# A change to a kernel

A Trainium2 kernel in raw Bass. Each change is traced through the code before it is run; then its result is given, and at the end why.

## The inputs

From the reference program:

~~~python
kernel_name = 'mk_adaln_ffn_d1_seqx_r4_d3d012'
_drawn_inputs = setup_inputs
def setup_inputs(seed: int=0):
    np.random.seed(seed)
    _w = jnp.asarray
    def _rec_inputs():
        import jax
        import jax.numpy as jnp
        _rk = jax.random.key(seed)
        x = -1.394e-06 + 0.9999 * jax.random.normal(jax.random.fold_in(_rk, 1), (4, 512, 512), jnp.float32)
        _lenS = 512 - jax.random.randint(jax.random.fold_in(_rk, 7), (4,), 0, max(1, 512 // 4) + 1, jnp.int32)
        _lenS2 = 512 - jax.random.randint(jax.random.fold_in(_rk, 8), (4,), 0, max(1, 512 // 4) + 1, jnp.int32)
        cond_2048 = -0.00499425 + 1.0058 * jax.random.normal(jax.random.fold_in(_rk, 11), (4, 512), jnp.float32)
        return (x, cond_2048)
    x, cond_2048 = _rec_inputs()
    def _L0_cond_setup():
        import jax, jax.numpy as jnp
        import numpy as np
        B, T, D = (16, 128, 512)
        key = jax.random.key(seed)
        k0, k1, k2, k3 = jax.random.split(key, 4)
        scale = 1.0 / np.sqrt(D)
        return {'initial_state': jax.random.normal(k0, (B, D), jnp.float32), 'inputs': jax.random.normal(k1, (B, T, D), jnp.float32), 'W_ih': jax.random.normal(k2, (D, 3 * D), jnp.float32) * scale, 'W_hh': jax.random.normal(k3, (D, 3 * D), jnp.float32) * scale, 'b_ih': jnp.zeros((3 * D,), jnp.float32), 'b_hh': jnp.zeros((3 * D,), jnp.float32)}
    _L0_cond_all = _L0_cond_setup()
    _L0_cond_in = {k: v for k, v in _L0_cond_all.items() if k in ('W_ih', 'W_hh', 'b_ih', 'b_hh')}
    del _L0_cond_all
    def _L0_ffn_setup():
        import jax, jax.numpy as jnp
        import numpy as np
        B, T, D, E, H = (4, 512, 512, 4, 2048)
        TOPK = 2
        CAPACITY_FACTOR = 1
        key = jax.random.key(seed)
        k0, k1, k2, k3 = jax.random.split(key, 4)
        x = jax.random.normal(k0, (B, T, D), dtype=jnp.float32)
        Wg = jax.random.normal(k1, (D, E), dtype=jnp.float32) * 0.02
        bg = jnp.zeros((E,), dtype=jnp.float32)
        W1 = jax.random.normal(k2, (E, D, H), dtype=jnp.float32) * (1.0 / np.sqrt(D))
        W2 = jax.random.normal(k3, (E, H, D), dtype=jnp.float32) * (1.0 / np.sqrt(H))
        return {'x': x, 'Wg': Wg, 'bg': bg, 'W1': W1, 'W2': W2}
    _L0_ffn_all = _L0_ffn_setup()
    _L0_ffn_in = {k: v for k, v in _L0_ffn_all.items() if k in ('Wg', 'bg', 'W1', 'W2')}
    del _L0_ffn_all
    return {'x': x, 'cond_2048': cond_2048, 'L0_cond_W_ih': _L0_cond_in['W_ih'], 'L0_cond_W_hh': _L0_cond_in['W_hh'], 'L0_cond_b_ih': _L0_cond_in['b_ih'], 'L0_cond_b_hh': _L0_cond_in['b_hh'], 'L0_ffn_Wg': _L0_ffn_in['Wg'], 'L0_ffn_bg': _L0_ffn_in['bg'], 'L0_ffn_W1': _L0_ffn_in['W1'], 'L0_ffn_W2': _L0_ffn_in['W2']}
def setup_inputs(seed=0):
    import zlib
    import numpy as np
    out = dict(_drawn_inputs(seed))
    spreads = {'L0_cond_b_ih': (0.0, 0.1), 'L0_cond_b_hh': (0.0, 0.1), 'L0_ffn_bg': (0.0, 0.1)}
    factors = {'cond_2048': 3.948}
    for name, (base, spread) in spreads.items():
        noise = np.random.default_rng([zlib.crc32(name.encode()), seed]).standard_normal(out[name].shape)
        drawn = base * np.exp(spread * noise) if base else spread * noise
        out[name] = jnp.asarray(drawn.astype(out[name].dtype))
    for name, factor in factors.items():
        out[name] = (out[name] * factor).astype(out[name].dtype)
    return out
~~~

## The kernel

This version passes the check below. Parts that the changes do not touch are left out, as marked.

~~~python
from contextlib import ExitStack
import numpy as np
import concourse.bass as bass
from concourse import mybir
ALU = mybir.AluOpType
ACT = mybir.ActivationFunctionType
AX = mybir.AxisListType
RMAX = bass.bass_isa.ReduceOp.max
F32 = mybir.dt.float32
F16 = mybir.dt.float16
BF16 = mybir.dt.bfloat16
I32 = mybir.dt.int32
P = 128
SEG = 16
BURN = 8
ROUGH = 20
FILLED = 24
# ... lines 18 to 24 stand in the diff
    NB, T, D = x.shape
    N = NB * T
    E, _, H = w1.shape
    CAP = N // E
    L = T // SEG
    COLS = NB * SEG
    KD = D // P
    KH = H // P
    NT = N // P
    NG = CAP // P
    ROW = D + E
    GCOLS = 512
# ... lines 37 to 42 stand in the diff
            return ctx.enter_context(nc.sbuf_tensor(name, shape, dt))
        def sem(name):
            return ctx.enter_context(nc.semaphore(name))
        ps = ctx.enter_context(nc.psum_tensor("ps", [P, 8, 512], F32))
# ... lines 47 to 50 left out
        gi = big[:, :].rearrange("p (n j g c) -> p n j g c", n=NC_, j=KD, g=3)
        CHUNK_GI = 3 * KD * GCOLS
        gi_rz = big[:, :].bitcast(F16).rearrange("p (n j q) -> p n j q", n=NC_, j=KD)[:, :, :, 0:4 * GCOLS].rearrange(
# ... lines 54 to 71 left out
        CHUNKS, CHUNK = 4, WM // 4
        whh_parts = wa[:, 0:KD * 3 * D].bitcast(F16).rearrange("p (k i m) -> p k i m", k=KD, i=2)
# ... lines 74 to 89 left out
        rz = gru_tmp(2 * KD * COLS).rearrange("p (j g c) -> p j g c", j=KD, g=2)
        rn = gru_tmp(KD * COLS).rearrange("p (j c) -> p j c", j=KD)
# ... lines 92 to 97 stand in the diff
        ocand_s = ocand[:, :, :].rearrange("p j (b s) -> p j b s", s=SEG)
        halves = sb("halves", [P, 2, KD, 2, COLS], F16)
        halves_s = halves[:, :, :, :, :].rearrange("p d k i (b s) -> p d k i b s", s=SEG)
        diag = sb("diag", [P, 2, P], BF16)
# ... lines 102 to 108 left out
        before = sb("before", [P, P], BF16)
# ... lines 110 to 112 left out
        bhh = sb("bhh", [P, 12])
        bsum = sb("bsum", [P, 12])
# ... lines 115 to 128 stand in the diff
        un_y = sb("un_y", [P, 1])
        un_gates = sb("un_gates", [P, 1])
        gates_scale = sb("gates_scale", [P, 1])
        bhn_s = sb("bhn_s", [P, KD])
        neg_scale = sb("neg_scale", [P, 1])
# ... lines 134 to 154 left out
        idx_out = sb("idx_out", [P, NG], I32)
        p_out = sb("p_out", [P, NG])
# ... lines 157 to 165 stand in the diff
            gathered tok_turned tokT_ready ffn1_mm hid_ready ffn2_mm y_ready scattered latched w_peak w_peak_all w_scaled w_high w_low prep hid_made hid_high y_scaled tok_high
            tables sp_waited pool_waited dve_waited pe_waited act_waited pool_consts""".split()
        S = {name: sem(name) for name in names}
# ... lines 169 to 171 left out
        S["x_loaded"] = [sem(f"x_loaded_{n}") for n in range(NC_)]
# ... lines 173 to 175 left out
        w_src = {W1: w1.rearrange("e (c p) h -> e p c h", p=P),
                 W2: w2.rearrange("e (c k p) d -> e p c k d", p=P, c=CHUNKS)}
        rows_dst = hs_rows.rearrange("(c n v) d -> v c n d", v=2, c=COLS)
        ROWS_B = 4
        HIGH, LOW = 0, 1
# ... lines 181 to 206 stand in the diff
            return KD * (i - ROUGH)
        MADE_ROUND, STEPS_ROUND = KD * (L + 1), KD * L
        FIRST = BURN + L
        MADE_F, LOWS_F, STEPS_F = made(FIRST), lows(FIRST), KD * FIRST
        @block.sync
        def _(sp):
            sp.dma_start(x_first, x_t[:, CHUNK_ORDER[0], :, :]).then_inc(S["x_loaded"][0], 16)
# ... lines 214 to 216 left out
            sp.dma_start(xT[:, 1, :, :], x_t[:, CHUNK_ORDER[1], :, :]).then_inc(S["x_loaded"][1], 16)
# ... lines 218 to 224 left out
            def load(which, e, fetched):
                for c in range(CHUNKS):
# ... lines 227 to 230 left out
                    src = w_src[which][bass.ds(e, 1), :, c]
                    if which == W1:
                        src = src.rearrange("o p h -> (o p) h")
                    else:
                        src = src.rearrange("o p k d -> (o p) k d")
# ... lines 236 to 245 left out
            with sp.Fori(1, E) as e:
                load(W1, e, 2 * e)
                load(W2, e, 2 * e + 1)
            sp.wait_ge(S["out_init"], 16)
            sp.wait_ge(S["rows_stored"], 32 * (NT // ROWS_B))
            sp.wait_ge(S["scattered"], 16 * NG * E)
# ... lines 252 to 261 stand in the diff
                if m % 4 == 0:
                    pe.wait_ge(S["wih_loaded"][m // 4], 16)
                for k in range(KD):
                    mm = pe.matmul(ps[:, 4 + m % 4, :], wih_sb[:, k, m * P:(m + 1) * P], x_first[:, k, :],
                                   start=(k == 0), stop=(k == KD - 1))
                mm.then_inc(S["gi_mm"], 1)
            def fill(first, last):
                for n in range(first, last):
                    q = n // GI_MMS
                    tile, left = 12 + n // (KD * 3), n % (KD * 3)
                    k, product = divmod(left, 3)
                    w, t = PRODUCTS[product]
                    m = TILES[tile][1]
                    if left == 0:
                        if n % GI_MMS == 0:
                            pe.wait_ge(S["wih_split"], KD)
                            pe.wait_ge(S["x_split"], KD * (q + 1))
                        bank_free(tile)
                    mm = pe.matmul(ps[:, 4 + tile % 4, :], wih_parts[:, w, k, m * P:(m + 1) * P],
# ... lines 281 to 342 stand in the diff
                gates_rough(i % 2, i)
            pe.wait_ge(S["whh_ready"], WHH_PIECES)
            for i in range(ROUGH, FIRST + L):
                if i < FILLED:
                    fill(FILL_STEP * i, FILL_STEP * i + FILL_STEP)
                if i == ROUGH:
                    pe.wait_ge(S["gi_low"], 8 * 3)
# ... lines 350 to 357 stand in the diff
                        for u in range(2):
                            done = KD * STEPS_C * c + 4 * u
                            gates(u, c, bass.ds(2 * COLS * i + u * COLS, COLS), base + 8 * i + done,
                                  low_base + 8 * i + done, steps + 8 * i + done)
            def any_apart(count):
                pe.wait_ge(S["worst_ready"], count)
                pe.matmul(ps[0:1, 4, 0:1], worst[:, 2:3], ones[:, 0:1], start=True, stop=True).then_inc(S["worst_mm"], 1)
            any_apart(1)
            pe.wait_ge(S["flag_ready"], 1)
            pe.sem_inc(S["pe_waited"], 1)
# ... lines 368 to 381 left out
            for n in range(NT):
# ... lines 383 to 385 left out
                for k in range(KD):
                    mm = pe.matmul(turn_ps[:, n % 4, k // 2, k % 2, :], states_of(n, k), turn[:, k, :], start=True, stop=True)
                mm.then_inc(S["turned"], 1)
            with pe.Fori(0, SEARCH_PASSES) as i:
                pe.wait_ge(S["above_ready"], i + 1)
                for n in range(NT):
                    mm = pe.matmul(ps[:, 6, 0:E * NCAND], onesb[:, :], above[:, n, :, :].rearrange("p e c -> p (e c)"),
# ... lines 393 to 425 left out
            def expert(e, last):
# ... lines 427 to 439 left out
                for g in range(NG):
                    if g >= 2:
                        pe.wait_ge(S["y_ready"], NG * e + g - 1)
                    for k in range(KH):
                        if g == 0:
                            pe.wait_ge(S["hid_ready"], KH * e + k + 1)
                        for n, (w, h) in enumerate(PRODUCTS):
                            mm = pe.matmul(ps[:, 2 + g % 2, :], hid[:, h, k, g * P:(g + 1) * P], w2p[:, w, k, :],
# ... lines 448 to 457 left out
        def _(act):
# ... lines 459 to 464 left out
            act.activation(worst[:, 3:4], ones[:, 0:1], ACT.Sigmoid).then_inc(S["tables"], 1)
            act.wait_ge(S["tables"], 1)
            act.wait_ge(S["bias_ready"], 1)
            def wih_high(k):
                act.activation(wih_parts[:, HIGH, k, :], wih_sb[:, k, :], ACT.Copy,
                               scale=scale[:, WIH:WIH + 1]).then_inc(S["wih_high"], 1)
            def whh_high(k):
                act.activation(whh_parts[:, k, HIGH, :], whh_sb[:, k, :], ACT.Copy,
                               scale=scale[:, WHH:WHH + 1]).then_inc(S["whh_high"], 1)
            def x_high(q, k):
                if q > 0 and k == 0:
# ... lines 476 to 500 stand in the diff
            wih_high(0)
            wih_high(1)
            first_tile(4)
# ... lines 504 to 509 left out
            act.wait_ge(S["gates_known"], 1)
            whh_high(0)
            first_tile(7)
            whh_high(1)
            whh_high(2)
            first_tile(8)
# ... lines 516 to 548 stand in the diff
                    continue
                for t in range(12 + 3 * i // 2, 12 + 3 * (i + 1) // 2):
# ... lines 551 to 558 left out
            act.sem_inc(S["act_waited"], 1)
# ... lines 560 to 606 left out
        def _(pool):
# ... lines 608 to 619 left out
            pool.affine_select(out=columns[0:COLS], in_=columns[0:COLS], compare_op=ALU.is_ge, fill=1.0, base=0,
                               pattern=[[0, 2], [-1, COLS]], channel_multiplier=1).then_inc(S["consts_pool"], 1)
# ... lines 622 to 631 left out
            pool.memset(earlier[:, :, :], 0.0).then_inc(S["pool_consts"], 1)
            pool.wait_ge(S["pool_consts"], 6)
# ... lines 634 to 640 stand in the diff
            pool.partition_all_reduce(peak_all[:, X1:X1 + 1], peak[:, X1:X1 + 1], P, RMAX).then_inc(S["peak_known"], 1)
            pool.wait_ge(S["consts_dve"], 1)
# ... lines 643 to 649 stand in the diff
                def low_part(j):
                    pool.wait_ge(S["state_done"], base + (j + 1 - KD * (ROUGH - 1)))
# ... lines 652 to 662 stand in the diff
                    return lambda j: halves[:, i % 2, j, HIGH, :]
                if i < FIRST:
# ... lines 665 to 721 left out
        def _(dve):
# ... lines 723 to 727 left out
            dve.memset(halves[:, 0, :, :, :], 0.0).then_inc(S["high_ready"], KD)
            dve.sem_inc(S["rn_done"], KD)
# ... lines 730 to 734 left out
            dve.wait_ge(S["steps_made"], 1)
            dve.wait_ge(S["small_loaded"], 16 * 5)
# ... lines 737 to 742 stand in the diff
                ins.then_inc(S["chain"], 1)
                dve.wait_ge(S["chain"], link_n[0])
            def pow2(cols):
# ... lines 746 to 755 left out
            for g in range(3):
                dve.wait_ge(S["wih_loaded"][g], 16)
                dve.tensor_reduce(chunk_peak[:, g:g + 1], wih_sb[:, :, g * D:(g + 1) * D], AX.XY, ALU.max,
                                  apply_absolute_value=True).then_inc(S["chain"], 1)
# ... lines 760 to 765 left out
            link(dve.tensor_reduce(peak[:, X0:X0 + 1], xT[:, 1, :, :], AX.XY, ALU.max, apply_absolute_value=True))
            dve.tensor_tensor(peak[:, X0:X0 + 1], peak[:, X0:X0 + 1], chunk_peak[:, 3:4], ALU.max)
            link(dve.tensor_reduce(peak[:, WIH:WIH + 1], chunk_peak[:, 0:3], AX.X, ALU.max))
# ... lines 769 to 785 stand in the diff
                dve.wait_ge(S["wih_high"], k + 1)
                dve.scalar_tensor_tensor(wih_parts[:, LOW, k, :], wih_sb[:, k, :], scale[:, WIH:WIH + 1],
                                         wih_parts[:, HIGH, k, :], ALU.mult, ALU.subtract).then_inc(S["wih_split"], 1)
            def x_low(qk):
                q, k = qk
                dve.wait_ge(S["x_high"], KD * q + k + 1)
                dve.scalar_tensor_tensor(x_parts[:, q, LOW, k, :], xT[:, q + 1, k, :],
                                         scale[:, X0 + min(q, 1):X0 + min(q, 1) + 1],
                                         x_parts[:, q, HIGH, k, :], ALU.mult, ALU.subtract).then_inc(S["x_split"], 1)
            for k in range(KD):
                dve.wait_ge(S["whh_loaded"][k], 16)
                ins = dve.tensor_reduce(chunk_peak[:, k:k + 1], whh_sb[:, k, :], AX.X, ALU.max, apply_absolute_value=True)
                if k < KD - 1:
# ... lines 799 to 804 left out
            dve.sem_inc(S["peak_ready"], 1)
            wih_low(KD - 1)
            rz_low(6)
            dve.wait_ge(S["peak_known"], 2)
# ... lines 809 to 814 left out
            dve.sem_inc(S["gates_known"], 1)
# ... lines 816 to 818 left out
            for n in range(2, NC_):
                dve.wait_ge(S["x_loaded"][n], 16)
            link(dve.tensor_reduce(peak[:, X1:X1 + 1], hx[:, 2 * KD * GCOLS:KD * N], AX.X, ALU.max,
# ... lines 822 to 828 stand in the diff
            for q in range(2):
                ins = dve.tensor_scalar(diag[:, q, :], ident[:, :], un_gi[:, q:q + 1], 1.0 / GI_TO, ALU.mult, ALU.mult)
            link(ins)
            dve.sem_inc(S["diag_ready"], 1)
            dve.sem_inc(S["gi_known"], 1)
            def whh_low(n):
                k, g = divmod(n, 3)
                cols = slice(g * D, (g + 1) * D)
                dve.wait_ge(S["whh_high"], k + 1)
                dve.scalar_tensor_tensor(whh_parts[:, k, LOW, cols], whh_sb[:, k, cols], scale[:, WHH:WHH + 1],
                                         whh_parts[:, k, HIGH, cols], ALU.mult, ALU.subtract).then_inc(S["whh_ready"], 1)
            def step(gi_n, after, src, base, low, moved=False, between=()):
                dst = 1 - src
                if moved:
                    old = lambda a, j: a[:, j, :, 0:SEG - 1]
                    ocand_, zh_ = ocand_s, zh_s
                    high_of = lambda j: halves_s[:, dst, j, HIGH, :, 1:SEG]
                else:
                    old = lambda a, j: a[:, j, :]
# ... lines 848 to 854 stand in the diff
                    dve.wait_ge(S["rn_done"], base + (KD + j + 1))
# ... lines 856 to 871 stand in the diff
                                               scale[:, STATE:STATE + 1], None, ALU.mult))
                    link(dve.tensor_scalar(halves_s[:, dst, :, HIGH, :, 0:1], h0[:, :, :].unsqueeze(3),
                                           scale[:, STATE:STATE + 1], None, ALU.mult))
# ... lines 875 to 889 stand in the diff
                for n, (f, j) in enumerate(exact if low else rough):
                    f(j)
# ... lines 892 to 898 stand in the diff
                    ins = dve.tensor_copy(starts(k), ends(k))
                ins.then_inc(S["start_saved"], 1)
                dve.wait_ge(S["start_saved"], 3 * count + 1)
                dve.tensor_copy(halves[:, 0, :, HIGH, :], starts_all).then_inc(S["start_saved"], 1)
                dve.wait_ge(S["start_saved"], 3 * count + 2)
                dve.sem_inc(S["high_ready"], KD)
                dve.tensor_tensor(halves[:, 0, :, LOW, :], starts_all, halves[:, 0, :, HIGH, :],
                                  ALU.subtract).then_inc(S["start_saved"], 1)
                dve.wait_ge(S["start_saved"], 3 * count + 3)
                dve.sem_inc(S["low_ready"], KD)
                dve.sem_inc(S["last_low_ready"], KD)
# ... lines 910 to 912 left out
            for i in range(FIRST + L):
                q, s = divmod(i, STEPS_C)
# ... lines 915 to 921 stand in the diff
                    after = lambda j, i=i: carried[:, (i + 1) % 2, j, :]
                else:
                    after = lambda j, i=i: hs[:, j, i - FIRST + 1, :]
# ... lines 925 to 935 stand in the diff
                    with dve.Fori(0, STEPS_C // 2) as i:
                        for u in range(2):
                            slot = STEPS_C * c + 2 * i + (u + 1)
                            step(lambda j, u=u: gi[:, bass.ds(c, 1), j, 2, bass.ds(2 * COLS * i + u * COLS, COLS)
                                                   ].rearrange("p o c -> p (o c)"),
                                 lambda j, slot=slot: hs[:, j, bass.ds(slot, 1), :].rearrange(
                                     "p k o c -> p (k o) c" if isinstance(j, slice) else "p o c -> p (o c)"),
                                 u, steps + KD * STEPS_C * c + 8 * i + 4 * u, True)
            def check(count):
                dve.wait_ge(S["low_ready"], count * MADE_ROUND + (LOWS_F + MADE_ROUND))
                dve.wait_ge(S["state_done"], count * STEPS_ROUND + (STEPS_F + STEPS_ROUND - KD * (ROUGH - 1)))
                for k in range(KD):
                    dve.tensor_tensor(gap_s[:, k, :, 0:SEG - 1], hs_s[:, k, L, :, 0:SEG - 1], hs_s[:, k, 0, :, 1:SEG],
                                      ALU.subtract)
                dve.tensor_reduce(worst[:, 1:2], hs[:, :, L, :], AX.XY, ALU.max, apply_absolute_value=True
                                  ).then_inc(S["check_a"], 2)
                dve.wait_ge(S["check_a"], 4 * count + 2)
                dve.tensor_reduce(worst[:, 0:1], gap_s[:, :, :, 0:SEG - 1], AX.XYZ, ALU.max, apply_absolute_value=True
                                  ).then_inc(S["check_a"], 1)
                dve.wait_ge(S["check_a"], 4 * count + 3)
                dve.scalar_tensor_tensor(worst[:, 2:3], worst[:, 1:2], TOL, worst[:, 0:1],
                                         ALU.mult, ALU.is_lt).then_inc(S["worst_ready"], 1)
                next_start(count)
                dve.wait_ge(S["worst_mm"], count + 1)
                dve.tensor_copy(flag[0:1, bass.ds(count, 1)], ps[0:1, 4, 0:1]).then_inc(S["check_a"], 1)
# ... lines 961 to 978 left out
            def chunk_max(which, c, order):
                dve.wait_ge(S["stage_loaded"][c], 16 * order + 16)
                dve.tensor_reduce(chunk_peak[:, c:c + 1], stage[:, c * CHUNK:(c + 1) * CHUNK], AX.X, ALU.max,
                                  apply_absolute_value=True).then_inc(S["chunk_peaks"], 1)
# ... lines 983 to 1072 left out
                dve.tensor_reduce(thr[:, :], keep[:, :, :], AX.X, ALU.max).then_inc(S["chain"], 1)
# ... lines 1074 to 1159 left out
    kd, steps = d // P, t // SEG
# ... lines 1161 to 1174 left out
def kernel(**inputs):
# ... lines 1176 to 1179 left out
    for name, a in laid_out(inputs).items():
        a = np.ascontiguousarray(a)
        arrays[f"in_{name}"] = a
        args.append(nc.dram_tensor(f"in_{name}", a.shape, mybir.dt.from_np(a.dtype), kind="ExternalInput").ap())
# ... lines 1184 to 1190 left out
~~~

## The check

Each version is built for the chip and then run in the instruction-level simulator with its race detector on. The run must end, and the outputs must be finite and agree with the reference within bounds. A version can fail by a data race, a semaphore race, a deadlock, NaN or inf, wrong values, a read of memory that it has not written, or a refusal by the build. The simulator fills memory that was never written with NaN and refuses most reads of bytes that still belong to an earlier tile. The race detector takes semaphore waits and drains, with what follows from them, as order. Queue order serves between TensorE's matmuls and transposes, except in the row-tile case below; on another engine it does not order a compute instruction's write after an earlier compute instruction's read, whatever the distance. It also counts as data races, when nothing orders them, two engines on one PSUM bank and 32-partition quadrant, reads included; two matmuls from different row tiles of one tiling mode into one bank and quadrant; and two Pool instructions in which different Q7 cores both read or both write the same 16 partitions, the cores being counted from each operand's start partition. A wait on an engine's compute instruction covers its earlier compute instructions. Most reads of SBUF or PSUM bytes last written under another tensor's name are refused, padding included.

## Change 1, to the kernel above

~~~diff
--- before.py
+++ after.py
@@ -18,7 +18,7 @@
 TOL = float(2.0 ** -20)
 SCALE_TO = 10
 HIDDEN_TO = float(2.0 ** -16)
-WHH, STATE, W1, W2, WIH, X0, X1 = range(7)
+WHH, STATE, W1, W2, WIH, X0, BIAS, X1 = range(8)
 SEARCH_BITS = 3
 SEARCH_PASSES = 10
 def gru_moe(nc, x, x_t, cond_t, w_ih, w_hh, b_ih, b_hh, wg, bg, w1, w2, hs_rows, out):
@@ -37,6 +37,7 @@
     NC_ = N // GCOLS
     STEPS_C = GCOLS // COLS
     NCAND = 2 ** SEARCH_BITS
+    GI_RING = 3
     assert 2 * COLS == P and KD == 4 and NC_ == 4 and STEPS_C == BURN == 8 and NG == 4 and E == 4
     with ExitStack() as ctx:
         def sb(name, shape, dt=F32):
@@ -92,6 +93,7 @@
         cand_in = gru_tmp(KD * COLS).rearrange("p (j c) -> p j c", j=KD)
         cand = gru_tmp(KD * COLS).rearrange("p (j c) -> p j c", j=KD)
         zh = gru_tmp(KD * COLS).rearrange("p (j c) -> p j c", j=KD)
+        wz = sb("wz", [P, KD, COLS])
         zh_s = zh[:, :, :].rearrange("p j (b s) -> p j b s", s=SEG)
         assert gone[0] <= KD * H
         ocand = sb("ocand", [P, KD, COLS])
@@ -115,14 +117,17 @@
         h0 = sb("h0", [P, KD, NB])
         wg_sb = sb("wg_sb", [P, KD, E])
         bg_sb = sb("bg_sb", [P, E])
-        peak = sb("peak", [P, 7])
-        peak_all = sb("peak_all", [P, 7])
-        scale = sb("scale", [P, 7])
-        unscale = sb("unscale", [P, 7])
+        peak = sb("peak", [P, 8])
+        peak_all = sb("peak_all", [P, 8])
+        scale = sb("scale", [P, 8])
+        unscale = sb("unscale", [P, 8])
         un_gi = sb("un_gi", [P, 2])
-        first_scale = sb("first_scale", [P, 1])
+        gi_scale = sb("gi_scale", [P, 2])
+        bias_gi = sb("bias_gi", [P, 2, 8])
+        gi_full = sb("gi_full", [P, GI_RING, GCOLS])
         bsum_g = sb("bsum_g", [P, 12])
         warm = sb("warm", [P, 1])
+        bias_room = sb("bias_room", [P, 1])
         chunk_peak = sb("chunk_peak", [P, 4])
         hid_scale = sb("hid_scale", [P, 1])
         un_hid_in = sb("un_hid_in", [P, 1])
@@ -157,9 +162,8 @@
         turn = sb("turn", [P, KD, P + E])
         turn_ps = ps[:, :, 0:2 * (P + E)].rearrange("p (n b) (k c) -> p n b k c", b=2, k=2)
         gate_ps = ps[:, 0:4, 0:3 * COLS].rearrange("p j (g c) -> p j g c", g=3)
-        update_ps = ps[:, 4:8, 0:COLS]
         names = """small_loaded out_init consts_pool consts_dve bias_ready
-             gi_mm gi_high gi_low gi_n_done diag_ready r_done z_done gates_known gi_known x_known wih_high wih_split whh_high x_high x_split peak_ready peak_known chain whh_ready zh_done warmed high_ready state_done low_ready last_low_ready gates_mm rn_done
+             gi_mm gi_high gi_low gi_kept diag_ready sig_done wz_done gates_known gi_known x_known wih_high wih_split whh_high x_high x_split peak_ready peak_known chain whh_ready zh_done warmed high_ready state_done low_ready last_low_ready gates_mm rn_done
             candin_ready tanh_done ocand_done start_saved check_a worst_ready worst_mm flag_ready
             gru_over turned probs_in rows_copied rows_stored steps_made exp_in exp_done
             above_ready turn_ready shares_added chunk_peaks total_mm masks_ready eq_mm sel_ready pos_mm pos_ready slots_ready list_mm idx_ready
@@ -181,26 +185,27 @@
         W2_SPLIT_AT = (4, 6, 8, 10)
         PRODUCTS = ((HIGH, HIGH), (HIGH, LOW), (LOW, HIGH))
         INJECT = 2
-        ORDER = ((INJECT, 0, 0), (INJECT, 1, 0), (HIGH, 0, 0), (INJECT, 2, 0), (HIGH, 1, 0), (HIGH, 2, 0),
-                 (HIGH, 2, 1), (HIGH, 1, 1), (INJECT, 3, 0), (HIGH, 0, 1), (HIGH, 3, 0), (HIGH, 3, 1),
-                 (LOW, 0, 0), (HIGH, 1, 2), (HIGH, 0, 2), (LOW, 0, 1), (HIGH, 0, 3), (LOW, 0, 2),
-                 (LOW, 1, 1), (LOW, 0, 3), (HIGH, 1, 3), (LOW, 1, 0), (LOW, 1, 3), (LOW, 1, 2),
-                 (HIGH, 2, 2), (HIGH, 2, 3), (LOW, 2, 3), (LOW, 2, 1), (LOW, 2, 2), (LOW, 2, 0),
-                 (HIGH, 3, 2), (LOW, 3, 1), (HIGH, 3, 3), (LOW, 3, 2), (LOW, 3, 3), (LOW, 3, 0))
+        ORDER = ((INJECT, 0, 0), (INJECT, 1, 0), (INJECT, 2, 0), (HIGH, 1, 0), (HIGH, 2, 0), (HIGH, 0, 0),
+                 (LOW, 0, 0), (HIGH, 1, 1), (LOW, 1, 0), (HIGH, 2, 1), (INJECT, 3, 0), (HIGH, 0, 1),
+                 (HIGH, 1, 2), (LOW, 1, 1), (LOW, 2, 1), (HIGH, 0, 2), (LOW, 0, 1), (HIGH, 0, 3),
+                 (LOW, 0, 2), (LOW, 0, 3), (HIGH, 1, 3), (LOW, 1, 3), (LOW, 1, 2), (LOW, 2, 0),
+                 (HIGH, 2, 3), (LOW, 2, 2), (LOW, 2, 3), (HIGH, 2, 2), (LOW, 3, 0), (LOW, 3, 3),
+                 (HIGH, 3, 3), (LOW, 3, 1), (HIGH, 3, 0), (LOW, 3, 2), (HIGH, 3, 1), (HIGH, 3, 2))
         FILLS = (13, 2, 2, 1)
         FILL_STEP = sum(FILLS)
         GI_MMS = 12 * KD * 3
         assert FILL_STEP * STEPS_C == GI_MMS
         CHUNK_ORDER = (3, 0, 1, 2)
         WHH_PIECES = 3 * KD
-        INJECT_AT = 12
+        WHH_AT = {5: (0, 1), 6: (2, 3), 7: (4, 5), 8: (6, 7), 13: (8, 9), 14: (10,), 15: (11,)}
         GI_TO = float(2.0 ** -16)
+        BIAS_TO = float(2.0 ** -8)
+        LOW_BY = "DDDD"
+        POOL_LOWS = LOW_BY.count("P")
         TILES = tuple((CHUNK_ORDER[0], m) for m in range(12)) + tuple(
             (c, 4 * g + j) for c in CHUNK_ORDER[1:] for j in range(KD) for g in range(3))
         def rz_count(t):
             return sum(m < 8 for _, m in TILES[:t])
-        def n_count(t):
-            return t - rz_count(t)
         def made(i):
             return KD * i
         def lows(i):
@@ -252,10 +257,8 @@
         @block.tensor
         def _(pe):
             def bank_free(t):
-                if t >= 4 and TILES[t - 4][1] < 8:
-                    pe.wait_ge(S["gi_low"], rz_count(t - 3))
-                elif t >= 4:
-                    pe.wait_ge(S["gi_n_done"], n_count(t - 3))
+                if t >= 4:
+                    pe.wait_ge(S["gi_kept"], t - 3)
             pe.wait_ge(S["x_loaded"][0], 16)
             for m in range(12):
                 bank_free(m)
@@ -281,62 +284,49 @@
                                    x_parts[:, q, t, k, :], start=(left == 0), stop=(left == KD * 3 - 1))
                     if left == KD * 3 - 1:
                         mm.then_inc(S["gi_mm"], 1)
-            def gate_of(j, g, apart):
-                return update_ps[:, j, :] if g == 1 and apart else gate_ps[:, j, g, :]
-            def unit(h, j, k, src, products, stop, apart):
+            def unit(h, j, k, src, products, stop):
                 for w in products:
                     for g in range(3):
-                        mm = pe.matmul(gate_of(j, g, apart), whh_parts[:, k, w, (4 * g + j) * P:(4 * g + j + 1) * P],
+                        mm = pe.matmul(gate_ps[:, j, g, :], whh_parts[:, k, w, (4 * g + j) * P:(4 * g + j + 1) * P],
                                        halves[:, src, k, h, :], start=False,
                                        stop=(stop and w == products[-1]), skip_group_check=True)
                 if stop:
                     mm.then_inc(S["gates_mm"], 1)
-            def inject(j, c, cols, parts, steps, apart):
+            def inject(j, c, cols, parts, steps):
                 pe.wait_ge(S["rn_done"], steps + j + 1)
-                pe.wait_ge(S["z_done"], steps + j + 1)
-                scaled = diag[:, 1 if c in (1, 2) else 0, :]
                 for part in parts:
-                    if apart:
-                        for g in range(2):
-                            pe.matmul(gate_of(j, g, True), scaled, gi_rz[:, c, j, part, g, cols],
-                                      start=(part == HIGH), stop=False, skip_group_check=True)
-                    else:
-                        pe.matmul(gate_ps[:, j, 0:2, :], scaled, gi_rz[:, c, j, part, :, cols],
-                                  start=(part == HIGH), stop=False, skip_group_check=True)
+                    pe.matmul(gate_ps[:, j, 0:2, :], diag[:, 1 if c in (1, 2) else 0, :], gi_rz[:, c, j, part, :, cols],
+                              start=(part == HIGH), stop=False, skip_group_check=True)
             def place(i):
                 return (i // STEPS_C + CHUNK_ORDER[0]) % NC_, slice(i % STEPS_C * COLS, (i % STEPS_C + 1) * COLS)
             def gates_rough(src, i):
                 n = FILL_STEP * i
                 for k in range(KD):
-                    if k == 0:
-                        fill(n, n + INJECT_AT)
-                        if i % STEPS_C == 0:
-                            pe.wait_ge(S["gi_high"], 8 * (i // STEPS_C) + 8)
-                        for j in range(KD):
-                            inject(j, *place(i), (HIGH,), KD * i, False)
-                        fill(n + INJECT_AT, n + FILLS[0])
-                    else:
-                        fill(n + sum(FILLS[:k]), n + sum(FILLS[:k + 1]))
+                    fill(n + sum(FILLS[:k]), n + sum(FILLS[:k + 1]))
+                    if k == 0 and i % STEPS_C == 0:
+                        pe.wait_ge(S["gi_high"], 8 * (i // STEPS_C) + 8)
                     pe.wait_ge(S["high_ready"], made(i) + k + 1)
                     for j in range(KD):
-                        unit(HIGH, j, k, src, (HIGH,), k == KD - 1, False)
-            def gates(src, c, cols, base, low_base, steps, apart=True):
+                        if k == 0:
+                            inject(j, *place(i), (HIGH,), KD * i)
+                        unit(HIGH, j, k, src, (HIGH,), k == KD - 1)
+            def gates(src, c, cols, base, low_base, steps):
                 seen = set()
                 done = dict.fromkeys(range(KD), 0)
                 for h, j, k in ORDER:
                     if h == INJECT:
-                        inject(j, c, cols, (HIGH, LOW), steps, apart)
+                        inject(j, c, cols, (HIGH, LOW), steps)
                         continue
                     if (h, k) not in seen:
                         seen.add((h, k))
                         if h == HIGH:
                             pe.wait_ge(S["high_ready"], base + k + 1)
-                        elif k < KD - 1:
-                            pe.wait_ge(S["low_ready"], low_base + k + 1)
                         else:
-                            pe.wait_ge(S["last_low_ready"], low_base + KD)
+                            by = LOW_BY[k]
+                            pe.wait_ge(S["low_ready" if by == "P" else "last_low_ready"],
+                                       low_base + LOW_BY[:k].count(by) + 1)
                     done[j] += 1
-                    unit(h, j, k, src, (HIGH, LOW) if h == HIGH else (HIGH,), done[j] == 2 * KD, apart)
+                    unit(h, j, k, src, (HIGH, LOW) if h == HIGH else (HIGH,), done[j] == 2 * KD)
             pe.wait_ge(S["diag_ready"], 1)
             pe.wait_ge(S["whh_high"], KD)
             for i in range(ROUGH):
@@ -350,8 +340,7 @@
                 if i == FILLED:
                     pe.wait_ge(S["gi_high"], 8 * NC_)
                     pe.wait_ge(S["gi_low"], 8 * NC_)
-                    pe.wait_ge(S["gi_n_done"], KD * NC_)
-                gates(i % 2, *place(i), made(i), lows(i), KD * i, i >= FILLED)
+                gates(i % 2, *place(i), made(i), lows(i), KD * i)
             def run(base, low_base, steps):
                 for c in range(NC_):
                     with pe.Fori(0, STEPS_C // 2) as i:
@@ -476,25 +465,29 @@
                     act.wait_ge(S["x_split"], KD * q)
                 act.activation(x_parts[:, q, HIGH, k, :], xT[:, q + 1, k, :], ACT.Copy,
                                scale=scale[:, X0 + min(q, 1):X0 + min(q, 1) + 1]).then_inc(S["x_high"], 1)
-            def first_tile(m):
-                act.wait_ge(S["gi_mm"], m + 1)
-                if m < 8:
-                    act.activation(gi_rz[:, CHUNK_ORDER[0], m % 4, HIGH, m // 4, :], ps[:, 4 + m % 4, :], ACT.Copy,
-                                   scale=first_scale[:, 0:1]).then_inc(S["gi_high"], 1)
-                else:
-                    act.activation(gi[:, CHUNK_ORDER[0], m % 4, 2, :], ps[:, 4 + m % 4, :], ACT.Identity,
-                                   bias=bsum_g[:, m:m + 1], scale=gates_scale[:, 0:1]).then_inc(S["gi_n_done"], 1)
-            def tile(t):
+            def keep_tile(t, q, sc, g_sc):
                 c, m = TILES[t]
                 act.wait_ge(S["gi_mm"], t + 1)
                 if m < 8:
-                    act.activation(gi_rz[:, c, m % 4, HIGH, m // 4, :], ps[:, 4 + t % 4, :], ACT.Copy, scale=GI_TO
-                                   ).then_inc(S["gi_high"], 1)
+                    if rz_count(t) >= GI_RING:
+                        act.wait_ge(S["gi_low"], rz_count(t) - GI_RING + 1)
+                    act.activation(gi_full[:, rz_count(t) % GI_RING, :], ps[:, 4 + t % 4, :], ACT.Identity,
+                                   bias=bias_gi[:, q, m:m + 1], scale=sc).then_inc(S["gi_kept"], 1)
                 else:
                     act.activation(gi[:, c, m % 4, 2, :], ps[:, 4 + t % 4, :], ACT.Identity, bias=bsum_g[:, m:m + 1],
-                                   scale=un_gi[:, 1 if c in (1, 2) else 0:2 if c in (1, 2) else 1]
-                                   ).then_inc(S["gi_n_done"], 1)
-            act.sem_inc(S["z_done"], KD)
+                                   scale=g_sc).then_inc(S["gi_kept"], 1)
+            def first_tile(m):
+                keep_tile(m, 0, gi_scale[:, 0:1], gates_scale[:, 0:1])
+                if m < 8:
+                    act.wait_ge(S["gi_kept"], m + 1)
+                    rz_high(m)
+            def rz_high(t):
+                c, m = TILES[t]
+                act.activation(gi_rz[:, c, m % 4, HIGH, m // 4, :], gi_full[:, rz_count(t) % GI_RING, :], ACT.Copy
+                               ).then_inc(S["gi_high"], 1)
+            def tile(t):
+                q = 1 if TILES[t][0] in (1, 2) else 0
+                keep_tile(t, q, GI_TO, un_gi[:, q:q + 1])
             act.wait_ge(S["x_known"], 1)
             for m in range(4):
                 first_tile(m)
@@ -516,33 +509,25 @@
             whh_high(3)
             for m in range(9, 12):
                 first_tile(m)
-            def step(base, apart=True):
-                def reset_gate(j):
+            def step(base):
+                def sig(j):
                     act.wait_ge(S["gates_mm"], base + j + 1)
-                    act.activation(rz[:, j, 0, :], gate_ps[:, j, 0, :], ACT.Sigmoid, bias=bsum[:, j:j + 1],
-                                   scale=un_gates[:, 0:1]).then_inc(S["r_done"], 1)
-                def update_gate(j):
-                    if apart:
-                        act.wait_ge(S["gates_mm"], base + j + 1)
-                    else:
-                        act.wait_ge(S["rn_done"], base + (KD + j + 1))
-                    act.activation(rz[:, j, 1, :], update_ps[:, j, :] if apart else gate_ps[:, j, 1, :], ACT.Sigmoid, bias=bsum[:, KD + j:KD + j + 1],
-                                   scale=un_gates[:, 0:1]).then_inc(S["z_done"], 1)
+                    act.activation(rz[:, j, :, :], gate_ps[:, j, 0:2, :], ACT.Sigmoid,
+                                   scale=un_gates[:, 0:1]).then_inc(S["sig_done"], 1)
+                def kept_of(j):
+                    act.wait_ge(S["sig_done"], base + j + 1)
+                    act.activation(wz[:, j, :], rz[:, j, 1, :], ACT.Identity, bias=scale[:, STATE:STATE + 1],
+                                   scale=neg_scale[:, 0:1]).then_inc(S["wz_done"], 1)
                 def tanh(j):
                     act.wait_ge(S["candin_ready"], base + j + 1)
                     act.activation(cand[:, j, :], cand_in[:, j, :], ACT.Tanh,
                                    scale=un_gates[:, 0:1]).then_inc(S["tanh_done"], 1)
-                alone = ((reset_gate, 0), (update_gate, 0), (reset_gate, 1), (update_gate, 1), (tanh, 0),
-                         (reset_gate, 2), (tanh, 1), (update_gate, 2), (reset_gate, 3), (tanh, 2),
-                         (update_gate, 3), (tanh, 3))
-                shared = ((reset_gate, 0), (reset_gate, 1), (update_gate, 0), (tanh, 0), (reset_gate, 2),
-                          (update_gate, 1), (tanh, 1), (reset_gate, 3), (update_gate, 2), (tanh, 2),
-                          (update_gate, 3), (tanh, 3))
-                for f, j in (alone if apart else shared):
+                for f, j in ((sig, 0), (sig, 1), (kept_of, 0), (sig, 2), (tanh, 0), (kept_of, 1), (tanh, 1), (sig, 3),
+                             (kept_of, 2), (tanh, 2), (kept_of, 3), (tanh, 3)):
                     f(j)
             act.wait_ge(S["gi_known"], 1)
             for i in range(FIRST + L):
-                step(KD * i, i >= FILLED)
+                step(KD * i)
                 if i == 2 * STEPS_C:
                     act.wait_ge(S["whh_ready"], WHH_PIECES)
                 if i >= FILLED:
@@ -634,7 +619,7 @@
             pool.affine_select(out=earlier[:, :, :], in_=earlier[:, :, :], compare_op=ALU.is_ge, fill=1.0, base=0,
                                pattern=[[-1, E], [1, E]], channel_multiplier=0).then_inc(S["consts_pool"], 1)
             pool.wait_ge(S["peak_ready"], 1)
-            pool.partition_all_reduce(peak_all[:, WIH:X0 + 1], peak[:, WIH:X0 + 1], P, RMAX).then_inc(S["peak_known"], 1)
+            pool.partition_all_reduce(peak_all[:, WIH:BIAS + 1], peak[:, WIH:BIAS + 1], P, RMAX).then_inc(S["peak_known"], 1)
             pool.wait_ge(S["peak_ready"], 2)
             pool.partition_all_reduce(peak_all[:, 0:2], peak[:, 0:2], P, RMAX).then_inc(S["peak_known"], 1)
             pool.wait_ge(S["peak_ready"], 3)
@@ -643,7 +628,7 @@
             pool.tensor_tensor(warm[:, :], ones[:, 0:1], ones[:, 0:1], ALU.mult).then_inc(S["warmed"], 1)
             def step(before, after, dst, base, low):
                 def carry(j):
-                    pool.wait_ge(S["z_done"], base + (KD + j + 1))
+                    pool.wait_ge(S["sig_done"], base + (j + 1))
                     if not isinstance(base, int):
                         pool.sem_inc(S["pool_waited"], 1)
                     pool.tensor_tensor(zh[:, j, :], rz[:, j, 1, :], before(j), ALU.mult).then_inc(S["zh_done"], 1)
@@ -652,11 +637,11 @@
                     if not isinstance(base, int):
                         pool.sem_inc(S["pool_waited"], 1)
                     pool.tensor_tensor(halves[:, dst, j, LOW, :], after(j), halves[:, dst, j, HIGH, :], ALU.subtract
-                                       ).then_inc(S["low_ready"], 2 if j == KD - 2 else 1)
+                                       ).then_inc(S["low_ready"], 1 + (KD - POOL_LOWS if j == POOL_LOWS - 1 else 0))
                 for j in range(KD):
                     carry(j)
                 if low:
-                    for j in range(KD - 1):
+                    for j in range(POOL_LOWS):
                         low_part(j)
             def held(i):
                 if i < ROUGH:
@@ -737,6 +722,7 @@
             dve.tensor_tensor(bsum[:, 0:8], bih[:, 0:8], bhh[:, 0:8], ALU.add)
             dve.tensor_copy(bsum[:, 8:12], bih[:, 8:12]).then_inc(S["bias_ready"], 1)
             dve.wait_ge(S["bias_ready"], 1)
+            dve.tensor_reduce(peak[:, BIAS:BIAS + 1], bsum[:, 0:8], AX.X, ALU.max, apply_absolute_value=True)
             link_n = [0]
             def link(ins):
                 link_n[0] += 1
@@ -769,17 +755,29 @@
             dve.sem_inc(S["peak_ready"], 1)
             dve.tensor_reduce(peak[:, STATE:STATE + 1], h0[:, :, :], AX.XY, ALU.max, apply_absolute_value=True)
             dve.wait_ge(S["peak_known"], 1)
+            link(dve.tensor_scalar(peak_all[:, WIH:WIH + 1], peak_all[:, WIH:WIH + 1], 1e-30, None, ALU.max))
+            link(dve.reciprocal(bias_room[:, :], peak_all[:, WIH:WIH + 1]))
+            link(dve.scalar_tensor_tensor(bias_room[:, :], peak_all[:, BIAS:BIAS + 1], BIAS_TO, bias_room[:, :],
+                                          ALU.mult, ALU.mult))
+            link(dve.tensor_tensor(peak_all[:, X0:X0 + 1], peak_all[:, X0:X0 + 1], bias_room[:, :], ALU.max))
             pow2(slice(WIH, X0 + 1))
-            link(dve.scalar_tensor_tensor(first_scale[:, :], scale[:, WIH:WIH + 1], GI_TO, scale[:, X0:X0 + 1],
-                                          ALU.mult, ALU.mult))
+            def gi_scales(q):
+                link(dve.scalar_tensor_tensor(gi_scale[:, q:q + 1], scale[:, WIH:WIH + 1], GI_TO,
+                                              scale[:, X0 if q == 0 else X1:(X0 if q == 0 else X1) + 1],
+                                              ALU.mult, ALU.mult))
+                link(dve.tensor_scalar(bias_gi[:, q, :], bsum[:, 0:8], gi_scale[:, q:q + 1], None, ALU.mult))
+            gi_scales(0)
             dve.sem_inc(S["x_known"], 1)
+            def rz_high(t):
+                c, m = TILES[t]
+                dve.wait_ge(S["gi_kept"], t + 1)
+                dve.tensor_copy(gi_rz[:, c, m % 4, HIGH, m // 4, :], gi_full[:, rz_count(t) % GI_RING, :]
+                                ).then_inc(S["gi_high"], 1)
             def rz_low(t):
                 c, m = TILES[t]
                 dve.wait_ge(S["gi_high"], rz_count(t + 1))
-                dve.scalar_tensor_tensor(gi_rz[:, c, m % 4, LOW, m // 4, :], ps[:, 4 + t % 4, :],
-                                         first_scale[:, 0:1] if t < 12 else GI_TO,
-                                         gi_rz[:, c, m % 4, HIGH, m // 4, :], ALU.mult, ALU.subtract
-                                         ).then_inc(S["gi_low"], 1)
+                dve.tensor_tensor(gi_rz[:, c, m % 4, LOW, m // 4, :], gi_full[:, rz_count(t) % GI_RING, :],
+                                  gi_rz[:, c, m % 4, HIGH, m // 4, :], ALU.subtract).then_inc(S["gi_low"], 1)
             for m in range(4):
                 rz_low(m)
             def wih_low(k):
@@ -822,7 +820,9 @@
                                    apply_absolute_value=True))
             dve.sem_inc(S["peak_ready"], 1)
             dve.wait_ge(S["peak_known"], 3)
+            link(dve.tensor_tensor(peak_all[:, X1:X1 + 1], peak_all[:, X1:X1 + 1], bias_room[:, :], ALU.max))
             pow2(slice(X1, X1 + 1))
+            gi_scales(1)
             dve.tensor_tensor(un_gi[:, 0:1], unscale[:, WIH:WIH + 1], unscale[:, X0:X0 + 1], ALU.mult)
             link(dve.tensor_tensor(un_gi[:, 1:2], unscale[:, WIH:WIH + 1], unscale[:, X1:X1 + 1], ALU.mult))
             link(dve.tensor_scalar(un_gi[:, :], un_gi[:, :], gates_scale[:, 0:1], None, ALU.mult))
@@ -848,7 +848,7 @@
                     ocand_, zh_ = ocand, zh
                     high_of = lambda j: halves[:, dst, j, HIGH, :]
                 def reset(j):
-                    dve.wait_ge(S["r_done"], base + j + 1)
+                    dve.wait_ge(S["sig_done"], base + j + 1)
                     dve.scalar_tensor_tensor(rn[:, j, :], gate_ps[:, j, 2, :], bhn_s[:, j:j + 1], rz[:, j, 0, :],
                                              ALU.add, ALU.mult).then_inc(S["rn_done"], 1)
                 def candidate_in(j):
@@ -856,16 +856,14 @@
                     dve.tensor_tensor(cand_in[:, j, :], rn[:, j, :], gi_n(j), ALU.add).then_inc(S["candin_ready"], 1)
                 def one_less_z(j):
                     dve.wait_ge(S["tanh_done"], base + j + 1)
-                    dve.scalar_tensor_tensor(ocand[:, j, :], rz[:, j, 1, :], -1.0, cand[:, j, :],
-                                             ALU.add, ALU.mult).then_inc(S["ocand_done"], 1)
+                    dve.wait_ge(S["wz_done"], base + j + 1)
+                    dve.tensor_tensor(ocand[:, j, :], wz[:, j, :], cand[:, j, :], ALU.mult).then_inc(S["ocand_done"], 1)
                 def blend(j):
                     dve.wait_ge(S["zh_done"], base + j + 1)
                     dve.wait_ge(S["ocand_done"], base + j + 1)
-                    dve.scalar_tensor_tensor(high_of(j), old(ocand_, j), neg_scale[:, 0:1], old(zh_, j),
-                                             ALU.mult, ALU.add).then_inc(S["high_ready"], 1)
+                    dve.tensor_tensor(high_of(j), old(ocand_, j), old(zh_, j), ALU.add).then_inc(S["high_ready"], 1)
                 def keep_state(j):
-                    dve.scalar_tensor_tensor(after(j), old(ocand_, j), neg_scale[:, 0:1], old(zh_, j),
-                                             ALU.mult, ALU.add).then_inc(S["state_done"], 1)
+                    dve.tensor_tensor(after(j), old(ocand_, j), old(zh_, j), ALU.add).then_inc(S["state_done"], 1)
                 def first_column(after_too):
                     if after_too:
                         link(dve.tensor_scalar(hs_s[:, :, 0, :, 0:1], h0[:, :, :].unsqueeze(3),
@@ -875,15 +873,16 @@
                 def other_work(j):
                     for f, n in between:
                         f(n)
-                def last_low(j):
+                def low_part(j):
                     dve.wait_ge(S["state_done"], base + (j + 1 - KD * (ROUGH - 1)))
                     whole = hs[:, j, 0, :] if moved else after(j)
                     dve.tensor_tensor(halves[:, dst, j, LOW, :], whole, halves[:, dst, j, HIGH, :], ALU.subtract
-                                      ).then_inc(S["last_low_ready"], KD)
-                exact = ((reset, 0), (candidate_in, 0), (reset, 1), (candidate_in, 1), (one_less_z, 0), (blend, 0),
-                         (reset, 2), (one_less_z, 1), (candidate_in, 2), (blend, 1), (reset, 3), (candidate_in, 3),
-                         (keep_state, 0), (keep_state, 1), (one_less_z, 2), (one_less_z, 3), (blend, 2), (keep_state, 2),
-                         (blend, 3), (keep_state, 3))
+                                      ).then_inc(S["last_low_ready"], 1 + (POOL_LOWS if j == KD - 1 else 0))
+                exact = ((reset, 0), (candidate_in, 0), (reset, 1), (candidate_in, 1), (reset, 2),
+                         (one_less_z, 0), (candidate_in, 2), (blend, 0), (keep_state, 0), (one_less_z, 1),
+                         (low_part, 0), (blend, 1), (reset, 3), (candidate_in, 3), (one_less_z, 2),
+                         (keep_state, 1), (blend, 2), (low_part, 1), (one_less_z, 3), (keep_state, 2), (blend, 3),
+                         (keep_state, 3), (low_part, 2), (low_part, 3))
                 rough = ((reset, 0), (candidate_in, 0), (reset, 1), (candidate_in, 1), (one_less_z, 0), (reset, 2),
                          (blend, 0), (candidate_in, 2), (one_less_z, 1), (reset, 3), (blend, 1), (candidate_in, 3),
                          (one_less_z, 2), (blend, 2), (one_less_z, 3), (blend, 3), (other_work, 0))
@@ -892,7 +891,6 @@
                     if moved and n == 0:
                         first_column(low)
                 if low:
-                    last_low(KD - 1)
                     other_work(0)
             def shift(count, ends, starts, starts_all):
                 for k in range(KD):
@@ -915,7 +913,7 @@
                 c, cols = (q + CHUNK_ORDER[0]) % NC_, slice(s * COLS, (s + 1) * COLS)
                 moved = i in (BURN - 1, FIRST - 1)
                 if s == 0 and i <= FILLED:
-                    dve.wait_ge(S["gi_n_done"], KD * (q + 1))
+                    dve.wait_ge(S["gi_kept"], 12 * (q + 1))
                 if moved and i == FIRST - 1:
                     after = lambda j: hs_s[:, j, 0, :, 1:SEG]
                 elif i < FIRST:
@@ -925,11 +923,13 @@
                 between = []
                 if 0 < i < FILLED:
                     until = 3 * (i + 1) if i == FILLED - 1 else 3 * i
-                    between += [(rz_low, t) for t in range(12 + 3 * (i - 1) // 2, 12 + until // 2) if TILES[t][1] < 8]
-                if s < KD and q < 2:
-                    between.append((x_low, (q + 1, s)))
-                if KD <= i < KD + WHH_PIECES:
-                    between.append((whh_low, i - KD))
+                    for t in range(12 + 3 * (i - 1) // 2, 12 + until // 2):
+                        if TILES[t][1] < 8:
+                            between += [(rz_high, t), (rz_low, t)]
+                if 1 <= s <= KD and q < 2:
+                    between.append((x_low, (q + 1, s - 1)))
+                for n in WHH_AT.get(i, ()):
+                    between.append((whh_low, n))
                 step(lambda j, c=c, cols=cols: gi[:, c, j, 2, cols], after, i % 2, KD * i, i >= ROUGH - 1, moved, between)
             def run(steps):
                 with dve.Fori(0, NC_) as c:
~~~

### Trace

1. Hunks in order.
- Names: `BIAS` takes column 6, `X1` column 7. `GI_RING = 3`.
- New SBUF: `wz` [P,4,64], `gi_scale`, `bias_gi`, `gi_full` [P,3,512], `bias_room`; the peak and scale tiles grow to 8 columns.
- `update_ps` (banks 4-7) goes. Semaphores `gi_n_done`, `r_done`, `z_done` go; `gi_kept`, `sig_done`, `wz_done` come.
- `ORDER` is permuted. `WHH_AT`, `LOW_BY = "DDDD"` and `POOL_LOWS` are new.
- PE: `bank_free` waits `gi_kept`; gates r, z and n all sit in bank j; low waits are chosen by `LOW_BY`.
- ACT: `keep_tile` writes `gi_full` or `gi`; `rz_high` is called only from `first_tile`; `sig` covers two gates; `kept_of` writes `wz`.
- Pool: the reduce covers `WIH:BIAS+1`; `carry` waits `sig_done`; low parts run for `range(POOL_LOWS)`.
- DVE: bias peak, bias room, `gi_scales`, its own `rz_high`, `rz_low` from SBUF, simpler blend, `low_part` for every j, new `between` lists.

2. Columns. `WIH:BIAS + 1` is 4:7, that is WIH, X0 and BIAS. X1 at 7 is reduced alone later. `peak[:, BIAS]` is written by DVE before the chain of `link` waits that precede `peak_ready`, and a wait on a later DVE instruction covers it. `bias_room` is written by `link(dve.reciprocal(...))` before it is read. These close.

3. Space: `gi_full` is 3*512*4 = 6144 B per partition and `wz` is 1024 B. The total cannot be formed from the printed lines, so no sum is made.

4. Gate banks. Can ACT and DVE meet on bank j? `sig(j)` reads `gate_ps[:, j, 0:2, :]` after `gates_mm`. `reset(j)` reads `gate_ps[:, j, 2, :]` after `sig_done >= base + j + 1`. PE's next `inject` waits `rn_done >= steps + j + 1`, which follows both reads. The three engines take turns on bank j.

5. `ORDER` by count: j=0 has 8 units ending at (LOW,0,3), then j=1 ends at (LOW,1,2), j=2 at (HIGH,2,2) and j=3 at (HIGH,3,2). Each has 8 and they finish in the order 0,1,2,3, as `base + j + 1` needs. Each inject precedes its j's units.

6. Reuse of `wz` and `rz`. ACT rewrites them in step i after `gates_mm` of step i, which needs PE's four `high_ready` waits on the blends of step i-1. Each blend follows `ocand_done` (after `wz_done`) and `zh_done` (Pool's read). Ordered.

7. Ring `gi_full`. For rz number r >= 3, `keep_tile` waits `gi_low >= r - 2`, so the low read of number r-3 has finished, and it followed the high copy through `gi_high`. At r=3 this is `gi_low >= 1`, met by `rz_low(0)`, which DVE reaches after `x_known`. No overwrite is exposed.

8. Who increments `gi_high` for tiles 12 and above? Formerly ACT's `tile(t)` did. Now `tile` calls only `keep_tile`, which increments `gi_kept`. The copy is in DVE's list: `between += [(rz_high, t), (rz_low, t)]`. The `between` work runs in `(other_work, 0)`, the last entry of `rough`. The question is whether PE needs a tile before that point.

9. Trips by hand.
- i=0: PE waits `gi_high >= 8`; the eight first tiles on ACT meet it.
- i=1: range(12 + 0, 12 + 3//2) = tile 12.
- i=7: range(12 + 18//2, 12 + 21//2) = range(21, 22), tile 21.
- i=8: range(12 + 21//2, 12 + 24//2) = tiles 22 and 23.

Tiles 12..23 run j by j, g = 0,1,2, so the rz ones are 12,13,15,16,18,19,21,22. After DVE's step 7, `gi_high` = 8 + 7 = 15; tile 22 (m = 4+3 = 7) is missing.

10. PE at i=8: `if k == 0 and i % STEPS_C == 0: pe.wait_ge(S["gi_high"], 8 * (i // STEPS_C) + 8)` asks for 16. It stands before any `inject` or `unit` of step 8, so no `gates_mm` above 32 can come.

11. DVE at i=8: first `gi_kept >= 24`, which ACT can supply, since its step 7 range is 12 + 21//2 to 12 + 24//2, tiles 22 and 23. The call inside that loop is in left-out lines, but the diff does not touch it. Then `reset(0)` waits `sig_done >= 32 + 0 + 1`. ACT's `sig(0)` waits `gates_mm >= 33`. PE waits `gi_high >= 16`. The only remaining source is DVE's `rz_high(22)`, sixteen entries further on in the same step 8. The cycle DVE -> ACT -> PE -> DVE is closed.

12. Could another line give the sixteenth increment? ACT's `rz_high` is called from `first_tile` for m < 8 only, giving 8. The left-out lines are unchanged and the old code incremented `gi_high` only in the replaced `first_tile` and `tile` as far as printed. The old order worked because ACT issued tile 22's high at the end of its step 7; the new one is one step late.

13. Low halves. `low_part` on DVE gives `last_low_ready` 1,1,1,1 per step with POOL_LOWS = 0. PE waits `low_base + k + 1`, starting from 1 at i=20. Each `low_part(j)` follows `keep_state(j)` and `blend(j)`. Consistent.

14. `low_ready`, however, is still waited for: `dve.wait_ge(S["low_ready"], count * MADE_ROUND + (LOWS_F + MADE_ROUND))`. LOWS_F = 4*20 = 80 and MADE_ROUND = 4*33 = 132, so 212 at count 0. The old Pool gave 1+1+2 = 4 on each of the 53 low steps (19 to 71), exactly 212. Now `for j in range(POOL_LOWS)` runs zero times, and the increment `1 + (KD - POOL_LOWS if ...)` never issues. The printed `sem_inc(S["low_ready"], KD)` comes after the check. This is a second hang, later in the run.

15. Remaining places. `WHH_AT` covers pieces 0 to 11 by i=15, before ACT's wait at 16 and PE's at 20. `x_low` moves to s = 1..4, still before the fill of the next chunk at s = 0. DVE and ACT operands are same-partition SBUF tiles, or one PSUM input, and are legal.

16. Weighing: no unordered access was found before step 8. The hang at rough step 8 (15 of 16 on `gi_high`) is certain on every schedule, and the `low_ready` wait of 212 would stop the kernel even without it. The forecast is a deadlock, met first at i=8.

Verdict before the run: it deadlocks (chance of passing: 2 in 100).

### Result

The version read memory that it had not written, or went out of bounds.

~~~text
RuntimeError: Attempt to read data for sbuf tensor scale (id: 29) accessed memory that's uninitialized
~~~

## Trying a fix

The message names only the SBUF tensor `scale`, id 29. The change makes X0 5, BIAS 6 and X1 7, but `x_high` and `x_low` still index `X0 + min(q, 1)`, which is column 6 for q >= 1. The `pow2` calls for the columns from `WIH` on fill 4:6 and 7, so column 6 is never written. BIAS between X0 and X1 set it off. The repair must make X1 follow X0. Placing BIAS before WIH also serves likely left-out uses and keeps one reduce, now 4:7. Two further faults of the trace stand behind it: in steps 9 to 11, `rz_high(22)` runs one step late, and tile 34 likewise before i=16; in step 14, nothing supplies the 212 counts of `low_ready`. Both are mended, since the repaired scale only uncovers them.

~~~diff
--- before.py
+++ after.py
@@ -19,5 +19,5 @@
 SCALE_TO = 10
 HIDDEN_TO = float(2.0 ** -16)
-WHH, STATE, W1, W2, WIH, X0, BIAS, X1 = range(8)
+WHH, STATE, W1, W2, BIAS, WIH, X0, X1 = range(8)
 SEARCH_BITS = 3
 SEARCH_PASSES = 10
@@ -620,5 +620,5 @@
                                pattern=[[-1, E], [1, E]], channel_multiplier=0).then_inc(S["consts_pool"], 1)
             pool.wait_ge(S["peak_ready"], 1)
-            pool.partition_all_reduce(peak_all[:, WIH:BIAS + 1], peak[:, WIH:BIAS + 1], P, RMAX).then_inc(S["peak_known"], 1)
+            pool.partition_all_reduce(peak_all[:, BIAS:X0 + 1], peak[:, BIAS:X0 + 1], P, RMAX).then_inc(S["peak_known"], 1)
             pool.wait_ge(S["peak_ready"], 2)
             pool.partition_all_reduce(peak_all[:, 0:2], peak[:, 0:2], P, RMAX).then_inc(S["peak_known"], 1)
@@ -923,6 +923,7 @@
                 between = []
                 if 0 < i < FILLED:
-                    until = 3 * (i + 1) if i == FILLED - 1 else 3 * i
-                    for t in range(12 + 3 * (i - 1) // 2, 12 + until // 2):
+                    since = 3 * i if i % STEPS_C == 0 else 3 * (i - 1)
+                    until = 3 * (i + 1) if i % STEPS_C == STEPS_C - 1 else 3 * i
+                    for t in range(12 + since // 2, 12 + until // 2):
                         if TILES[t][1] < 8:
                             between += [(rz_high, t), (rz_low, t)]
@@ -943,5 +944,5 @@
                                  u, steps + KD * STEPS_C * c + 8 * i + 4 * u, True)
             def check(count):
-                dve.wait_ge(S["low_ready"], count * MADE_ROUND + (LOWS_F + MADE_ROUND))
+                dve.wait_ge(S["last_low_ready"], count * MADE_ROUND + (LOWS_F + MADE_ROUND))
                 dve.wait_ge(S["state_done"], count * STEPS_ROUND + (STEPS_F + STEPS_ROUND - KD * (ROUGH - 1)))
                 for k in range(KD):
~~~

Column X0 + 1 is X1 again, written before `gi_known`. DVE step 7 takes tiles 21 to 23 and step 8 none, so `gi_high` reaches 16 before PE needs it; step 15 gives 24 likewise. ACT supplies tile 22 after its step 7 with its ring wait already met. `last_low_ready` reaches 4 * 53 = 212. No space is added. The risks are left-out waits on `low_ready` and an untested race or value error later in the run. Chance of passing: 66 in 100.

The patched version passed the check.

The run confirms the combined patch; no hunk was tested alone, and nothing was run on a chip. It cures the bad read and both hangs, and keeps the change's design. DVE now makes the high and low parts of tiles 22 and 34 one step sooner; its ranges also reach tiles 23 and 35, but `TILES[t][1] < 8` passes over them. That ACT's left-out loop body keeps tiles 22 and 34 by then is assumed. "The repair must make X1 follow X0" is too strict: `x_high` and `x_low` could instead have named X1 for q >= 1, as `gi_scales` does. Should `LOW_BY` name Pool again, `check` would need a `low_ready` wait too.

## Why change 1 failed

An index computed as a neighbour plus one is good only while the names are adjacent. Two unchanged lines, in `x_high` and in `x_low`, index by position. Before the change X0 + 1 was X1, and that protected them. The first bad read is likely `x_high(1, 0)` on ACT, since `x_low` for (1, 0) waits `x_high >= 5` first, and DVE schedules that low at i = 1.

The rule that unwritten memory may as a rule not be read is the check's. By the code a chip would be harmed too: x chunks would be scaled by leftover bytes, while `un_gi` undoes X1's scale.

For the two waits the rule is that every count waited for must be issued by work that does not itself stand behind the wait. Before the change ACT's `tile` gave `gi_high` at the end of its own step, and Pool's low parts gave `low_ready` its 4 per step.

The trace in hindsight. Step 2 went wrong. It followed `WIH:BIAS + 1` and X1 through the peaks, closed with "These close", and never looked for unchanged lines that compute a column from X0. Setting 5 + 1 beside the two printed `pow2` slices would have shown a column that no printed line writes. Step 15 then moved `x_low` in time without reading its scale operand.

The hangs of steps 8 to 12 and of step 14 survive a recount, but neither was seen in a run, because the bad read came first. The patched version removes both: its DVE step 7 also makes the high part of tile 22, its step 15 that of tile 34, and its `check` waits for the semaphore that DVE's low parts increment. Step 16 called the hang at i=8 the first fault, but the bad read is likely met at about i = 1.

To carry over. When a change inserts a name into an enumerated list of columns, search the unchanged lines for indices computed from a neighbouring name, and match each resulting number against the slices that write that tile.
